# Counting-sort ranks in the by-destination pass: in-group rank moved from a TensorE product with ones to a ScalarE accumulator output, with double-buffered `picked` and `earlier` placed over `xt`

A Trainium2 kernel in raw Bass, reviewed for correctness before it was run.

## The reference

~~~python
import numpy as np
import jax
import jax.numpy as jnp
def _softmax(x, axis=-1):
    return jax.nn.softmax(x, axis=axis)
def _gelu(x):
    return jax.nn.gelu(x, approximate=True)
def _silu(x):
    return jax.nn.silu(x)
def _sigmoid(x):
    return jax.nn.sigmoid(x)
def _layernorm(x, axis=-1, eps=1e-05):
    m = jnp.mean(x, axis=axis, keepdims=True)
    v = jnp.var(x, axis=axis, keepdims=True)
    return (x - m) / jnp.sqrt(v + eps)
def _scatter_add(tgt, idx, src, axis=0):
    return tgt.at[idx].add(src)
def _segment_sum(src, seg, n):
    return jax.ops.segment_sum(src, seg, n)
kernel_name = 'mk_gnn_preln_d2_gnn_r8_c65a3f'
def setup_inputs(seed: int=0):
    np.random.seed(seed)
    _w = jnp.asarray
    def _rec_inputs():
        import jax
        import jax.numpy as jnp
        _gk = jax.random.key(seed)
        x = -0.000202 + 1 * jax.random.normal(jax.random.fold_in(_gk, 1), (12500, 128), jnp.float32)
        _s = jax.random.randint(jax.random.fold_in(_gk, 2), (100000,), 0, 12500, jnp.int32)
        _d = jax.random.randint(jax.random.fold_in(_gk, 3), (100000,), 0, 12500, jnp.int32)
        _loop = jnp.arange(12500, dtype=jnp.int32)
        src = jnp.concatenate([_s, _d, _loop])
        dst = jnp.concatenate([_d, _s, _loop])
        _o = jnp.argsort(dst, stable=True)
        src = src[_o]
        dst = dst[_o]
        edge_attr_128 = -5.16925e-05 + 1.00005 * jax.random.normal(jax.random.fold_in(_gk, 11), (212500, 128), jnp.float32)
        return (x, src, dst, edge_attr_128)
    x, src, dst, edge_attr_128 = _rec_inputs()
    def _L0_gnn_setup():
        import jax, jax.numpy as jnp
        import numpy as np
        N_NODES = 6250
        N_EDGES = 200000
        IN_F = 128
        HEADS = 4
        HEAD_DIM = 32
        NEG_SLOPE = 0.2
        key = jax.random.key(seed)
        k1, k2, k3, k4 = jax.random.split(key, 4)
        x = jax.random.normal(k1, (N_NODES, IN_F), dtype=jnp.float32)
        edge_index = jax.random.randint(k2, (2, N_EDGES), 0, N_NODES, dtype=jnp.int64)
        W = jax.random.normal(k3, (HEADS * HEAD_DIM, IN_F), dtype=jnp.float32) * (1.0 / np.sqrt(IN_F))
        a = jax.random.normal(k4, (HEADS, 2 * HEAD_DIM), dtype=jnp.float32) * (1.0 / np.sqrt(2 * HEAD_DIM))
        return {'x': x, 'edge_index': edge_index, 'W': W, 'a': a}
    _L0_gnn_all = _L0_gnn_setup()
    _L0_gnn_in = {k: v for k, v in _L0_gnn_all.items() if k in ('W', 'a')}
    del _L0_gnn_all
    def _L1_gnn_setup():
        import jax, jax.numpy as jnp
        import numpy as np
        N_NODES = 6250
        N_EDGES = 100000
        HIDDEN = 128
        key = jax.random.key(seed)
        ks = jax.random.split(key, 6)
        h = jax.random.normal(ks[0], (N_NODES, HIDDEN), dtype=jnp.float32)
        edge_indices = jax.random.randint(ks[1], (2, N_EDGES), 0, N_NODES, dtype=jnp.int64)
        edge_attr = jax.random.normal(ks[2], (N_EDGES, HIDDEN), dtype=jnp.float32)
        scale = 1.0 / np.sqrt(3 * HIDDEN)
        W_weight = jax.random.normal(ks[3], (3 * HIDDEN, HIDDEN), dtype=jnp.float32) * scale
        b_weight = jnp.zeros((HIDDEN,), dtype=jnp.float32)
        W_gate = jax.random.normal(ks[4], (3 * HIDDEN, HIDDEN), dtype=jnp.float32) * scale
        b_gate = jnp.zeros((HIDDEN,), dtype=jnp.float32)
        return {'h': h, 'edge_indices': edge_indices, 'edge_attr': edge_attr, 'W_weight': W_weight, 'b_weight': b_weight, 'W_gate': W_gate, 'b_gate': b_gate}
    _L1_gnn_all = _L1_gnn_setup()
    _L1_gnn_in = {k: v for k, v in _L1_gnn_all.items() if k in ('W_weight', 'b_weight', 'W_gate', 'b_gate')}
    del _L1_gnn_all
    return {'x': x, 'src': src, 'dst': dst, 'edge_attr_128': edge_attr_128, 'L0_gnn_W': _L0_gnn_in['W'], 'L0_gnn_a': _L0_gnn_in['a'], 'L1_gnn_W_weight': _L1_gnn_in['W_weight'], 'L1_gnn_b_weight': _L1_gnn_in['b_weight'], 'L1_gnn_W_gate': _L1_gnn_in['W_gate'], 'L1_gnn_b_gate': _L1_gnn_in['b_gate']}
def reference(x, src, dst, edge_attr_128, L0_gnn_W, L0_gnn_a, L1_gnn_W_weight, L1_gnn_b_weight, L1_gnn_W_gate, L1_gnn_b_gate):
    import jax
    import jax.numpy as jnp
    def _L0_gnn_ref(x, edge_index, W, a):
        import jax, jax.numpy as jnp
        import numpy as np
        N_NODES = 6250
        N_EDGES = 200000
        IN_F = 128
        HEADS = 4
        HEAD_DIM = 32
        NEG_SLOPE = 0.2
        N = x.shape[0]
        h = (x @ W.T).reshape(N, HEADS, HEAD_DIM)
        src, dst = (edge_index[0], edge_index[1])
        a_src = a[:, :HEAD_DIM]
        a_dst = a[:, HEAD_DIM:]
        h_src = h[src]
        h_dst = h[dst]
        att = jnp.einsum('ehd,hd->eh', h_src, a_src) + jnp.einsum('ehd,hd->eh', h_dst, a_dst)
        att = jax.nn.leaky_relu(att, negative_slope=NEG_SLOPE)
        msgs = att[..., None] * h_src
        out = jax.ops.segment_sum(msgs, dst, num_segments=N)
        return out.reshape(N, HEADS * HEAD_DIM)
    def _L1_gnn_ref(h, edge_indices, edge_attr, W_weight, b_weight, W_gate, b_gate):
        import jax, jax.numpy as jnp
        import numpy as np
        N_NODES = 6250
        N_EDGES = 100000
        HIDDEN = 128
        row = edge_indices[0]
        col = edge_indices[1]
        edge_input = jnp.concatenate([h[row], h[col], edge_attr], axis=-1)
        messages = jax.nn.relu(edge_input @ W_weight + b_weight)
        gates = jax.nn.sigmoid(edge_input @ W_gate + b_gate)
        messages = messages * gates
        h_new = jax.ops.segment_sum(messages, row, num_segments=h.shape[0])
        return h_new
    edge_index = jnp.stack([src, dst])
    h = jnp.maximum(_layernorm(x, axis=-1), 0.0)
    x = x + _L0_gnn_ref(h, edge_index, L0_gnn_W, L0_gnn_a)
    h = jnp.maximum(_layernorm(x, axis=-1), 0.0)
    x = x + _L1_gnn_ref(h, edge_index, edge_attr_128, L1_gnn_W_weight, L1_gnn_b_weight, L1_gnn_W_gate, L1_gnn_b_gate)
    return x
_drawn_inputs = setup_inputs
def setup_inputs(seed=0):
    import zlib
    import numpy as np
    out = dict(_drawn_inputs(seed))
    spreads = {'L1_gnn_b_weight': (0.0, 0.1), 'L1_gnn_b_gate': (0.0, 0.1)}
    factors = {}
    for name, (base, spread) in spreads.items():
        noise = np.random.default_rng([zlib.crc32(name.encode()), seed]).standard_normal(out[name].shape)
        drawn = base * np.exp(spread * noise) if base else spread * noise
        out[name] = jnp.asarray(drawn.astype(out[name].dtype))
    for name, factor in factors.items():
        out[name] = (out[name] * factor).astype(out[name].dtype)
    return out
~~~

## The kernel before

This version passed the check below.

Parts that the change does not touch are left out, as marked.

~~~python
from contextlib import ExitStack
import concourse.bass as bass
from concourse import mybir
P = 128
F = 128
HEADS, HD = 4, 32
J = 8
GE = J * P
U = 4
V = 8
C = 4
PN = 128
NT = C * PN
TW = F + HEADS
YW = 2 * F + 1
XU = 4
B = 32
NODES_IN_BUCKET = 16
EPS = 1e-5
SLOPE = 0.2
FAR = -8.0
H = P // 2
LOW = 512
MIDDLE = 209 * LOW
ALU = mybir.AluOpType
ACT = mybir.ActivationFunctionType
AX = mybir.AxisListType
# ... lines 28 to 30 left out
def gnn_kernel(nc, x, src, dst, edge_attr, W, a, W_weight, b_weight, W_gate, b_gate, out):
    N, E = x.shape[0], src.shape[0]
    G = -(-E // (GE * U)) * U
    PAD = N + P
    PAD_SRC = -(-N // P) * P
    FULL, REST = E // GE, E % GE
    CH = [(k, min(P, G - k)) for k in range(0, G, P)]
    PADDED = [k for k, (g0, n) in enumerate(CH) if g0 + n > FULL]
    T = -(-N // NT)
    PN_LAST = (N - (T - 1) * NT) // C
    WINDOWS = -(-N // P)
    GU, GV = G // U, G // V
    GC = G + U
    TAIL = (G + 1) * GE - E
    KH = 2 * G + 4
    ZERO = -(-N // GU // 2) * 2
# ... lines 47 to 49 left out
    with ExitStack() as ctx:
        def sb(name, shape, dt=F32):
            return ctx.enter_context(nc.sbuf_tensor(name, shape, dt))
        def sem(name):
            return ctx.enter_context(nc.semaphore(name))
        def sems(name, n):
            return [sem(f"{name}{i}") for i in range(n)]
        def dram(name, shape, dt=F32):
            return nc.dram_tensor(name, shape, dt, kind="Internal").ap()
# ... lines 59 to 75 left out
        ident_b = sb("ident_b", [P, P], BF16)
        before_b = sb("before_b", [P, 4, P], BF16)
        before_3 = sb("before_3", [B, 4, B])
        ones = sb("ones", [P, P])
        ones_b = sb("ones_b", [P, B], BF16)
        zeros = sb("zeros", [P, 2 * F])
        masks = sb("masks", [P, B], I32)
        middle = sb("middle", [P, 1])
        eps = sb("eps", [P, 1])
        less_three = sb("less_three", [P, 1])
        tail = sb("tail", [P, 4, YW])
        w0 = sb("w0", [P, F])
# ... lines 88 to 91 left out
        bias_row = sb("bias_row", [1, 2 * F])
        bias = sb("bias", [P, 2 * F])
        srcf = sb("srcf", [P, GC, J])
        dstf = sb("dstf", [P, GC, J])
        src_i = sb("src_i", [P, G + V, J], I32)
        key = sb("key", [P, GC, 2, J], BF16)
        pos = sb("pos", [P, GC, J])
        ends = sb("ends", [P, 4])
        base = sb("base", [P, G + 1])
        span = sb("span", [P, G + 1])
        start = sb("start", [P, G + 1])
# ... lines 103 to 109 left out
        total = sb("total", [P, 6, B])
        counted = sb("counted", [P, 2, KH])
        ends_of = sb("ends_of", [P, B // 4])
        start_src = sb("start_src", [P, KH])
        win_src = sb("win_src", [P, KH])
        win_src_i = sb("win_src_i", [P, KH], I32)
        run0 = sb("run0", [P, B], I32)
        run = sb("run", [P, J + 1, B], I32)
        run_parts = sb("run_parts", [P, J, B], I32)
        digits = sb("digits", [P, 2, J, B], BF16)
        hot = sb("hot", [P, U, 4 * B * J], BF16)
        hot_t = sb("hot_t", [P, 2, J, P], BF16)
        earlier = sb("earlier", [P, J, P], BF16)
        picked = sb("picked", [P, J, B])
        xt = sb("xt", [P, XU, C, F])
        stats = sb("stats", [P, XU, C, 6])
        mv = sb("mv", [P, XU, C, 2])
        std = sb("std", [P, XU, C])
        rstd = sb("rstd", [P, XU, C])
        shifts = sb("shifts", [P, XU, C])
        xn = sb("xn", [P, XU, C, F])
        ht = sb("ht", [P, 2, NT])
        t0 = sb("t0", [P, XU, C, TW])
        sd0 = sb("sd0", [P, XU, C, 3, HEADS], BF16)
        sd_rest = sb("sd_rest", [P, XU, C, HEADS])
        sidx = sb("sidx", [P, V, J], I32)
# ... lines 136 to 154 left out
        ps = ctx.enter_context(nc.psum_tensor("ps", [P, 8, 512], F32))
# ... lines 156 to 160 left out
        SCORES = F + J * B
        turned_b = ps[:, 2, :].bitcast(BF16).rearrange("p (j e) -> p j e", j=J)
        hot_r = hot[:].rearrange("p t (r b j) -> p t r b j", r=4, b=B)
        hot_j = hot[:].rearrange("p t (j r b) -> p t j r b", j=J, r=4)
        to_edge_b = to_edge[:, 0, :].bitcast(BF16)[:, 0:GE]
        ab = rows[:].rearrange("p s j f -> p s (j f)")[:, :, 0:2 * C * 2 * F].rearrange(
            "p s (h c f) -> p s h c f", h=2, c=C)
        flat_gat = gat[:].rearrange("p s f -> p (s f)")
        eat = flat_gat[:, 0:4 * 4 * P].rearrange("p (r h n) -> p r h n", r=2, h=2)
        pre = flat_gat[:, 0:2 * J * 2 * F].rearrange("p (r j f) -> p r j f", r=2, j=J)
        sig = ea[:, 0:2, :].rearrange("p r (j f) -> p r j f", j=J)
        by_src = to_node[:].rearrange("p r n -> p (r n)").rearrange("p (s u a n) -> p s u a n", s=U, u=J // 2, a=2)
        def fetched(v):
            return gat[:, v, :] if v < U else rows[:, v - U].rearrange("p j f -> p (j f)")[:, 0:J * TW]
        sums = [xn[:, k % XU, k // XU, :] for k in range(V)]
        table_of = [h % 4 for h in range(2 * V)]
        near = hot[:, :, 0:J * H].rearrange("p s (a n u) -> p s a n u", a=2, n=H)
        iota_h = hot[:, 0, J * H:J * H + J // 2 * H].rearrange("p (n u) -> p n u", n=H)
        back = hot[:, 1, J * H:J * H + U * J].rearrange("p (s j) -> p s j", s=U)
        ids = t0[:].rearrange("p s c f -> p (s c f)")[:, 0:2 * GE].bitcast(I32).rearrange("p (c e) -> p c e", c=2)
        rel_rows = tail[:].rearrange("p c f -> p (c f)")[:, 0:GE].bitcast(BF16).rearrange("p (c e) -> p c e", c=2)
        def prep_int(k):
            return rows[:, k].rearrange("p j f -> p (j f)")[:, 0:2 * GE].bitcast(I32).rearrange(
                "p (s e) -> p s e", s=2)
        def prep_real(k, s):
# ... lines 186 to 221 left out
        run_dve, digits_up = sem("run_dve"), sem("digits_up")
        equal_ps, earlier_up, places_ps, picked_up, pos_up = (
            sem("equal_ps"), sem("earlier_up"), sem("places_ps"), sem("picked_up"), sem("pos_up"))
        ea_in, bw_in = sems("ea_in", U), sems("bw_in", U)
        ea_tp, ea_t, z1_up, part_up = sem("ea_tp"), sem("ea_t"), sem("z1_up"), sem("part_up")
# ... lines 227 to 236 left out
        N_PADS, N_CONST = 1 + 2 * len(PADDED), 29 + 2 * len(PADDED)
        N_WEIGHT = 16 * (1 + 2 * HEADS + 6 + 2)
        def used(t):
            return PN_LAST if isinstance(t, int) and t == T - 1 else PN
        def node_rows(table, t):
            return table[bass.ds(t * NT, used(t) * C), :].rearrange("(p c) f -> p (c f)", c=C)
        LAST, LC = 10, N * F // P // 10
        flat_rows = rows[:].rearrange("p s j f -> p (s j f)")
# ... lines 245 to 265 left out
        def _(sp):
# ... lines 267 to 311 left out
            with sp.Fori(0, passes) as w:
                sp.wait_ge(pass_go[0], w + 1)
                sp.sem_inc(past_waits, 1)
                with sp.Fori(0, GU) as i:
# ... lines 316 to 318 left out
                    for s in range(U):
                        sp.wait_ge(expanded, U * (w * GU + i) + s + 1)
                        sp.sem_inc(past_waits, 1)
                        first = window_start(U * i + s)
                        sp.dma_start(sdw[:, s, :], score_dst[bass.ds(first, P), :]).then_inc(sdw_in[s], 16)
                sp.sem_inc(pass_done[0], 1)
            sp.wait_ge(pass_done[0], 2 * passes + 1)
# ... lines 326 to 345 left out
            def load_window(turn, g, s):
                sp.wait_ge(z1_up, 4 * (U * turn + s + 1))
                sp.sem_inc(past_waits, 1)
                first = window_start(g)
                sp.dma_start(nodes_w[:, s, :], table_b[bass.ds(first, P), :]).then_inc(bw_in[s], 16)
            def load_part(turn, g, s, n):
                load_window(turn, g, s)
# ... lines 353 to 374 left out
            def load_rows(g, s):
                sp.dma_start(rows[:, s].rearrange("p (a j) f -> p a (j f)", a=2), parts[bass.ds(g * GE, GE), :].rearrange(
                    "(a p j) f -> p a (j f)", a=2, j=J // 2)).then_inc(rows_in[s], 16)
            with sp.Fori(0, passes2) as w:
                sp.wait_ge(pass_go[2], w + 1)
                sp.sem_inc(past_waits, 1)
                with sp.Fori(0, GU) as i:
                    for s in range(U):
                        sp.wait_ge(pre_up, 2 * (U * (w * GU + i) + s + 1))
                        load_rows(U * i + s, s)
                        for side in range(2):
                            first = sp.value_load(win_src_i[0:1, bass.ds(2 * (U * i + s) + side, 1)], min_val=0, max_val=N)
                            sp.dma_start(nodes_w[side * H:(side + 1) * H, s, :], table_a[bass.ds(first, H), :]).then_inc(
                                aw_in[s], 16)
                sp.sem_inc(pass_done[2], 1)
# ... lines 390 to 403 left out
        def _(pool):
            step = [0]
            def const(ins):
                step[0] += 1
                ins.then_inc(consts, 1)
                pool.wait_ge(consts, step[0])
            const(nc.gpsimd.memset(a_diag[:], 0.0))
            for k in PADDED:
                const(nc.gpsimd.memset(prep_int(k)[:, 0, :], PAD_SRC))
                const(nc.gpsimd.memset(prep_int(k)[:, 1, :], PAD))
            const(nc.gpsimd.memset(ones[:], 1.0))
            const(nc.gpsimd.memset(ones_b[:], 1.0))
            const(nc.gpsimd.memset(eps[:], EPS))
            const(nc.gpsimd.memset(less_three[:], -3.0))
            const(nc.gpsimd.iota(iota_n[:], [[1, P]], base=0, channel_multiplier=0,
                                 allow_small_or_imprecise_dtypes=True))
            const(nc.gpsimd.iota(iota_p[:], [[0, 1]], base=0, channel_multiplier=1,
                                 allow_small_or_imprecise_dtypes=True))
            const(nc.gpsimd.iota(place[:], [[GE // 2, KH]], base=0, channel_multiplier=0,
                                 allow_small_or_imprecise_dtypes=True))
            const(nc.gpsimd.iota(dump[:], [[P, J]], base=G * GE, channel_multiplier=1,
                                 allow_small_or_imprecise_dtypes=True))
            const(nc.gpsimd.iota(dump_k[:], [[P, J]], base=G * GE - MIDDLE, channel_multiplier=1,
                                 allow_small_or_imprecise_dtypes=True))
            const(nc.gpsimd.iota(iota_m[:], [[0, 4], [1, B]], base=0, channel_multiplier=0,
                                 allow_small_or_imprecise_dtypes=True))
            const(nc.gpsimd.iota(iota_u, [[0, B], [1, J]], base=0, channel_multiplier=0,
                                 allow_small_or_imprecise_dtypes=True))
            const(nc.gpsimd.affine_select(out=ident[:], in_=ones[:], pattern=[[-1, P]], compare_op=ALU.is_equal,
                                          fill=0.0, base=0, channel_multiplier=1))
            const(nc.gpsimd.affine_select(out=before_3[:], in_=ones[0:B, :].rearrange("p (r n) -> p r n", r=4),
                                          pattern=[[0, 4], [1, B]], compare_op=ALU.is_gt, fill=0.0, base=0,
                                          channel_multiplier=-1))
            const(nc.gpsimd.memset(before_b[:], 0.0))
            const(nc.gpsimd.affine_select(out=before_b[:], in_=before_b[:], pattern=[[0, 4], [1, P]],
                                          compare_op=ALU.is_gt, fill=FAR, base=0, channel_multiplier=-1))
            for d in range(2):
                const(nc.gpsimd.tensor_copy(iota_b[:, d], iota_n[:, 0:B].unsqueeze(2).to_broadcast([P, B, J])))
            const(nc.gpsimd.tensor_copy(ident_b[:], ident[:]))
            const(nc.gpsimd.memset(zeros[:], 0.0))
            for at, n, mask, less in ((0, B, LOW - 1, LOW // 2), (B, B, 0x3FFFF - (LOW - 1), MIDDLE), (2 * B, 2 * B, 0, 0)):
                const(nc.gpsimd.memset(masks[at:at + n, :], mask))
                const(nc.gpsimd.memset(middle[at:at + n, :], float(less)))
            const(nc.gpsimd.memset(tail[:], 0.0))
            const(nc.gpsimd.memset(tail[:, :, 2 * F:2 * F + 1], float(PAD_SRC)))
            const(nc.gpsimd.memset(dstf[:, G:GC, :], float(PAD)))
            assert step[0] == N_CONST, step[0]
            pool.wait_ge(edges_in, 96 * len(CH))
# ... lines 452 to 559 left out
        def _(pe):
# ... lines 561 to 618 left out
            def spread_rel(phase, i, s):
                pick_row = ident_b[:, bass.ds(U // 2 * i + s // 2, 1)].to_broadcast([P, P])
                for h in range(2):
                    mmi = pe.matmul(spread[:, h, :], pick_row, rel_rows[:, s % 2, h * GE // 2:(h + 1) * GE // 2],
# ... lines 623 to 626 left out
            zero_b = zeros[:].bitcast(BF16)
            pe.matmul(ps[:, 0, :], zero_b[:, 0:P], zero_b[:, 0:2 * 2 * F], start=True, stop=False)
            with pe.Fori(0, GU) as i:
                for s in range(U):
                    pe.wait_ge(hist_hot, U * i + s + 1)
                    for h in range(2):
                        mmi = pe.matmul(ps[:, 0, 2 * F * h:2 * F * (h + 1)],
                                        hot_r[:, s, 0, B // 2 * h:B // 2 * (h + 1), :].rearrange("p b u -> p (b u)"),
                                        hot_r[:, s, 2].rearrange("p b u -> p (b u)"), start=False, stop=False,
                                        skip_group_check=True)
                    mmi.then_inc(hist_ps, 1)
            pe.matmul(ps[:, 0, :], zero_b[:, 0:P], zero_b[:, 0:2 * 2 * F], start=False, stop=True).then_inc(hist_ps, 1)
            pe.wait_ge(hist_up, 1)
            for h in range(2):
                mmi = pe.matmul(ps[:, 1, 0:B], same[:, h, :], hist[:, h, :], start=(h == 0), stop=(h == 1))
            mmi.then_inc(total_ps, 1)
            pe.wait_ge(first_up, 1)
            pe.matmul(ps[:, 0, 0:1], before_3[:].rearrange("p r n -> p (r n)"), total[0:B, 1, B - 1:B], start=True,
                      stop=True).then_inc(first_ps, 1)
            pe.wait_ge(counted_up, 1)
            pe.matmul(ps[:, 2, 0:KH], ones[:], counted[:, 1, :], start=True, stop=True).then_inc(counted_ps, 1)
            pe.wait_ge(windows_known, 2)
            passes = pe.value_load(passes_i[0:1, 0, 2:3], min_val=1, max_val=WINDOWS)
            def find_places(s, q):
                pe.wait_ge(earlier_up, 2 * q + 2)
                for j in range(J):
                    at = ps[:, 4, F + j * B:F + (j + 1) * B]
                    pe.matmul(at, hot_t[:, s % 2, j, :], digits[:, s % 2, j, :], start=True, stop=False)
                    mmi = pe.matmul(at, earlier[:, j, :], ones_b[:], start=False, stop=True)
                mmi.then_inc(places_ps, 1)
            def turn_keys(s, q):
                pe.wait_ge(hot_up, q + 1)
                for j in range(J):
                    twice = hot_j[:, s, j].rearrange("p r b -> p (r b)")
                    pe.transpose(turned_b[:, j, :], twice, ident_b[:]).then_inc(turned_ps, 1)
                    mmi = pe.matmul(ps[:, 7, j * B:J * B], twice,
                                    hot_j[:, s, j, 2, :].unsqueeze(1).to_broadcast([P, J - j, B]),
                                    start=(j == 0), stop=(j == J - 1), skip_group_check=True)
                mmi.then_inc(counts_ps, 1)
            def sum_messages(s, q):
                pe.wait_ge(to_node0, q + 1)
                pe.wait_ge(copied0, q + 2)
                pe.wait_ge(msgs0, q + 1)
                out_ps = ps[:, 4, 0:F]
                for j in range(J):
                    mmi = pe.matmul(out_ps, to_node[:, s % 2, j * P:(j + 1) * P],
                                    msg[:, s % 2, j * F:(j + 1) * F], start=(j == 0), stop=(j == J - 1))
                mmi.then_inc(acc_up, 1)
            def match_keys(s, q):
                pe.wait_ge(turned_sb, 2 * q + 2)
                for h in range(2):
                    pe.matmul(ps[:, 3 + 3 * h, :], ident_b[:], before_b[:].rearrange("p t n -> p (t n)"),
                              start=True, stop=False, skip_group_check=True)
                    for j in range(4 * h, 4 * h + 4):
                        mmi = pe.matmul(ps[:, 3 + 3 * h, (j % 4) * P:(j % 4 + 1) * P], hot_t[:, s % 2, j, :],
                                        hot_t[:, s % 2, j, :], start=False, stop=(j % 4 == 3), skip_group_check=True)
                    mmi.then_inc(equal_ps, 1)
            def by_dst_step(s, q, i, turn, w, first):
                if s > 0 or not first:
                    pe.wait_ge(digits_up, q)
                    turn_keys((s - 1) % U, q - 1)
                    sum_messages((s - 1) % U, q - 1)
                    if s > 1 or not first:
# ... lines 690 to 700 left out
            with pe.Fori(0, passes) as w:
# ... lines 702 to 706 left out
                with pe.Fori(0, GU - 1) as i:
                    turn = pe.snap(w * GU + i + 1)
                    for s in range(U):
                        by_dst_step(s, U * turn + s, i + 1, turn, w, False)
                q = w * G + G
                pe.wait_ge(digits_up, q)
# ... lines 713 to 732 left out
            def edge_products(s, q, f, i, turn):
# ... lines 734 to 737 left out
                for k in range(4):
                    pe.wait_ge(part_up, 4 * q + k + 1)
                    for j in range(2 * k, 2 * k + 2):
                        z = ps[:, 4 + k, (j % 2) * 2 * F:(j % 2 + 1) * 2 * F]
                        pe.matmul(z, eat[:, s % 2, j // 4, (j % 4) * P:(j % 4 + 1) * P], w_edge[:],
                                  start=True, stop=False)
                        mmi = pe.matmul(z, to_edge[:, s % 2, j * P:(j + 1) * P], nodes_w[:, s, :],
                                        start=False, stop=True)
                    mmi.then_inc(z1_up, 1)
            with pe.Fori(0, passes) as w:
# ... lines 748 to 798 left out
            with pe.Fori(0, passes2) as w:
                for s in range(U):
                    by_src_step(s, w * G + s, w * GU, True)
                with pe.Fori(0, GU - 1) as i:
                    turn = pe.snap(w * GU + i + 1)
                    for s in range(U):
                        by_src_step(s, U * turn + s, turn, False)
                add_sources(U - 1, w * G + G - 1, w * GU + GU - 1)
                for s in range(1, U):
                    sum_rows(s, w * G + G - U + s)
        @block.scalar
        def _(act):
# ... lines 811 to 818 left out
                    act.dma_start(a_diag[h * HD:(h + 1) * HD, i * HEADS + h:i * HEADS + h + 1],
                                  a[h:h + 1, i * HD:(i + 1) * HD].rearrange("o d -> d o")).then_inc(weights, 16)
            for i, b in enumerate((b_weight, b_gate)):
                act.dma_start(bias_row[:, i * F:(i + 1) * F], b.rearrange("(o f) -> o f", o=1)).then_inc(weights, 16)
            act.sem_inc(copied0, 2)
            act.sem_inc(node_xn, XU)
            act.sem_inc(copied2, 2)
            act.sem_inc(x1_st, 16)
            act.sem_inc(node_out, 1)
            act.sem_inc(a_second, 2)
            act.sem_inc(ea_t, 2)
            act.sem_inc(part_up, 4)
            act.wait_ge(consts, N_CONST)
            def ids_out():
                for k, (g0, n) in enumerate(CH):
                    for s, to in enumerate((srcf, dstf)):
                        act.wait_ge(turned, 2 * k + s + 1)
                        for h in range(2):
                            nc.scalar.activation(
                                to[:, g0:g0 + n, 4 * h:4 * h + 4].rearrange("p g j -> p j g"),
                                ps[:, 4 * k + 2 * s + h, :].rearrange("p (j g) -> p j g", j=4)[:, :, 0:n],
                                ACT.Copy).then_inc(idx_up, 1)
            def root(n, s):
                act.wait_ge(node_var, n + 1)
                nc.scalar.activation(std[0:PN, s, :], mv[0:PN, s, :, 1], ACT.Sqrt,
                                     bias=eps[0:PN, :]).then_inc(node_std, 1)
            def normalise(n, s):
                act.wait_ge(node_scales, n + 1)
                for c in range(C // 2, C):
                    ins = nc.scalar.activation(xn[0:PN, s, c, :], xt[0:PN, s, c, :], ACT.Identity,
                                               scale=rstd[0:PN, s, c:c + 1], bias=shifts[0:PN, s, c:c + 1])
                ins.then_inc(node_xn, 1)
            def turned_out(layer, t, s):
                act.wait_ge(node_tp, t + layer * T + 1)
                nc.scalar.activation(ht[:, s % 2], tp[:, 0:NT], ACT.Relu).then_inc(node_ht, 1)
            def outs(layer, t, i, s):
                act.wait_ge(t_stored[s], 32 * (i + slot_rounds(s, layer) + 1))
# ... lines 856 to 893 left out
            with act.Fori(0, passes) as w:
                act.wait_ge(pass_go[0], w + 1)
                act.sem_inc(past_waits, 1)
                with act.Fori(0, GU) as i:
                    turn = act.snap(w * GU + i)
                    for s in range(U):
                        q = U * turn + s
                        act.sem_inc(past_waits, 1)
                        first = act.value_load(win_i[0:1, bass.ds(U * i + s, 1)], min_val=0, max_val=N)
                        for h in range(2):
                            act.wait_ge(turned_ps, 8 * q + 8)
                            nc.scalar.activation(hot_t[:, s % 2, 4 * h:4 * h + 4, :], turned_b[:, 4 * h:4 * h + 4, :],
                                                 ACT.Copy).then_inc(turned_sb, 1)
                        act.wait_ge(x1_st, 16 * (q + 1))
                        act.sem_inc(past_waits, 1)
                        act.dma_start(x1w[:], x1[bass.ds(first, P), :]).then_inc(x1_in, 16)
                        for h in range(2):
                            act.wait_ge(equal_ps, 2 * q + h + 1)
                            nc.scalar.activation(earlier[:, 4 * h:4 * h + 4, :].rearrange("p j e -> p (j e)"),
                                                 ps[:, 3 + 3 * h, :], ACT.Relu, bias=less_three[:]).then_inc(earlier_up, 1)
                        act.wait_ge(copied0, q + 3)
                        act.dma_start(x1[bass.ds(first, P), :], x1o[:]).then_inc(x1_st, 16)
                act.wait_ge(x1_st, 16 * (w * G + G + 1))
                act.sem_inc(pass_done[0], 1)
            nodes(1)
            def evict_turned(s, q):
                for h in range(2):
                    act.wait_ge(ea_tp, 2 * q + h + 1)
                    nc.scalar.activation(eat[:, s % 2, h, :], ps[:, 2 + h, :], ACT.Copy).then_inc(ea_t, 1)
            def evict_rows(s, q, turn):
                act.wait_ge(placed[s], 16 * J * turn + 32)
                for k in range(4):
# ... lines 926 to 959 left out
            def count_back(s, g, round):
                act.wait_ge(rows_in[s], 16 * round + 16)
                for a in range(2):
                    ins = nc.scalar.activation(back[:, s, 4 * a:4 * a + 4],
                                               rows[:, s, 4 * a:4 * a + 4, 2 * F:2 * F + 1].rearrange("p u o -> p (u o)"),
                                               ACT.Identity, scale=-1.0, bias=win_src[:, bass.ds(2 * g + a, 1)])
                ins.then_inc(back_up, 1)
            def widen(s, q):
                act.wait_ge(sum_up, q + 1)
# ... lines 969 to 981 left out
            with act.Fori(0, passes2) as w:
# ... lines 983 to 985 left out
                for v in range(V):
                    by_src_step(v, w * G + v, v, w * GV, True, False)
                with act.Fori(0, GV - 2) as i:
                    turn = act.snap(w * GV + i + 1)
                    for v in range(V):
                        by_src_step(v, V * turn + v, V * i + V + v, turn, False, False)
                turn = act.snap(w * GV + GV - 1)
                for v in range(V):
                    by_src_step(v, V * turn + v, G - V + v, turn, False, True)
                gate(U - 1, w * G + G - 1)
                for k in range(2):
# ... lines 997 to 1000 left out
            act.sem_inc(past_waits, 1)
            for k in range(LAST):
                if k >= 6:
                    act.wait_ge(both_added, k - 5)
                act.dma_start(sums_b(k), last_rows(late, k)).then_inc(both_in[k % 6], 16)
                act.dma_start(sums_c(k), last_rows(later, k)).then_inc(both_in[k % 6], 16)
                act.dma_start(sums_d(k), last_rows(latest, k)).then_inc(both_in[k % 6], 16)
        @block.vector
        def _(dve):
            dve.sem_inc(expanded, U)
            dve.sem_inc(node_xd, XU)
            dve.sem_inc(picked_up, 2)
            dve.sem_inc(digits_up, 1)
            dve.sem_inc(z1_up, 4 * U)
            dve.sem_inc(pre_up, 2 * U)
            dve.sem_inc(z2_up, 8)
            dve.sem_inc(m_up, 2)
            dve.sem_inc(sum_up, 4)
            dve.sem_inc(near_up, 4)
            dve.sem_inc(sums_added, V - 2)
            dve.sem_inc(b_second, 2)
            for k in range(3):
                dve.sem_inc(pass_done[k], 1)
            step = [0]
            def link(ins):
                step[0] += 1
                ins.then_inc(prep_dve, 1)
                dve.wait_ge(prep_dve, step[0])
            dve.wait_ge(w_ps, 1)
            nc.vector.tensor_copy(w0t[:, 0:F], ps[:, 0, 0:F]).then_inc(w_sb, 1)
            nc.vector.tensor_copy(w0t[:, F:TW + HEADS], ps[:, 1, 0:2 * HEADS]).then_inc(w_sb, 1)
            nc.vector.tensor_copy(bias[:], ps[:, 2, 0:2 * F]).then_inc(w_sb, 1)
            def passes_of(k, spans, bits):
                link(nc.vector.tensor_reduce(span_max[:, k:k + 1], spans, AX.X, ALU.max))
                link(nc.vector.tensor_copy(passes_i[:, k, 0:1], span_max[:, k:k + 1]))
                link(nc.vector.tensor_scalar(passes_i[:, k, 1:2], passes_i[:, k, 0:1], bits, None,
# ... lines 1037 to 1039 left out
            def group_limits():
                dve.wait_ge(edges_in, 96 * len(CH))
                link(nc.vector.memset(ends[:], 0.0))
                for k, (g0, n) in enumerate(CH):
                    e = prep_int(k)[0:n, 1, :]
                    link(nc.vector.tensor_reduce(ends[0:n, k:k + 1], e, AX.X, ALU.min))
                    link(nc.vector.scalar_tensor_tensor(prep_tmp[0:n], e, float(N), e, ALU.is_lt, ALU.mult))
                    link(nc.vector.tensor_reduce(ends[0:n, 2 + k:3 + k], prep_tmp[0:n], AX.X, ALU.max))
                link(nc.vector.tensor_tensor(ends[:, 2:4], ends[:, 2:4], ends[:, 0:2], ALU.subtract))
                dve.wait_ge(consts, N_CONST)
# ... lines 1050 to 1052 left out
            def group_windows():
                dve.wait_ge(prep_ps, 1)
                link(nc.vector.memset(base[:, G:G + 1], float(N)))
                for k, (g0, n) in enumerate(CH):
                    link(nc.vector.tensor_copy(base[:, g0:g0 + n], ps[:, 4, k * P:k * P + n]))
                    link(nc.vector.tensor_copy(span[:, g0:g0 + n], ps[:, 5, k * P:k * P + n]))
                passes_of(0, span[:, 0:G], 7)
# ... lines 1060 to 1068 left out
            def take_stats(layer, t, i, s):
                n = t + layer * T
                dve.wait_ge(x_in[s], 16 * (i + slot_rounds(s, layer) + 1))
                for c in range(C):
                    ins = nc.vector.bn_stats(stats[0:PN, s, c, :], xt[0:PN, s, c, :])
                ins.then_inc(node_dve, 1)
                dve.wait_ge(node_dve, n + 1)
                dve.sem_inc(past_waits, 1)
                for c in range(C):
                    ins = nc.vector.bn_aggr(mv[0:PN, s, c, :], stats[0:PN, s, c, :])
                ins.then_inc(node_var, 1)
            def take_scales(layer, t, s):
                n = t + layer * T
# ... lines 1082 to 1086 left out
                for c in range(C // 2):
                    ins = nc.vector.tensor_scalar(xn[0:PN, s, c, :], xt[0:PN, s, c, :], mv[0:PN, s, c, 0:1],
                                                  rstd[0:PN, s, c:c + 1], ALU.subtract, ALU.mult)
                ins.then_inc(node_xd, 1)
            def node_outs(t, i, s):
                dve.wait_ge(t_stored[s], 32 * (i + slot_rounds(s, 1) + 1))
# ... lines 1093 to 1108 left out
            def nodes(layer):
                def step(i, s, ahead=3, first=False):
                    if ahead >= 2:
                        take_scales(layer, XU * i + s + 2, (s + 2) % XU)
# ... lines 1113 to 1160 left out
            def relative(phase, of_edges, g, s):
                nc.vector.tensor_scalar(rel[:, s % U, :], of_edges, win[:, bass.ds(g, 1)], None, ALU.subtract).then_inc(
                    rel_up[phase], 1)
            def by_node(to):
# ... lines 1165 to 1184 left out
            def one_hot_once(s, g):
                return nc.vector.tensor_tensor(
                    hot_r[:, s, 0:4:2], iota_b[:, 0:2], key[:, bass.ds(g, 1), :, :].rearrange(
                        "p g d j -> p (g d) j").unsqueeze(2).to_broadcast([P, 2, B, J]), ALU.is_equal)
            dve.sem_inc(hist_ps, U)
# ... lines 1190 to 1204 left out
            link(nc.vector.tensor_tensor(
                masked, ps[:, 0, :].rearrange("p (h b u) -> p h b u", h=2, b=B),
                iota_u.rearrange("p (b u) -> p b u", b=B).unsqueeze(1).to_broadcast([P, 2, B, J]), ALU.mult))
            link(nc.vector.tensor_reduce(hist[:], masked, AX.X, ALU.add))
            dve.sem_inc(hist_up, 1)
            dve.wait_ge(total_ps, 1)
# ... lines 1211 to 1225 left out
            for r in range(4):
                ins = nc.vector.tensor_copy(ends_of[r * B:(r + 1) * B, :],
                                            total[r * B:(r + 1) * B, 3, r * part:(r + 1) * part])
                ins.then_inc(prep_dve, 1)
            step[0] += 4
            dve.wait_ge(prep_dve, step[0])
# ... lines 1232 to 1242 left out
            link(nc.vector.tensor_tensor(spans, spans, start_src[:, 0:2 * G], ALU.subtract))
            passes_of(1, spans, 6)
            passes = dve.value_load(passes_i[0:1, 0, 2:3], min_val=1, max_val=WINDOWS)
            passes2 = dve.value_load(passes_i[0:1, 1, 2:3], min_val=1, max_val=2 * WINDOWS)
            link(nc.vector.tensor_copy(start[:], base[:]))
            dve.wait_ge(ids_in, 48)
            for c in range(2):
                link(nc.vector.tensor_reduce(base_row[:, c:c + 1], ids[:, c, :], AX.X, ALU.min))
            link(nc.vector.tensor_copy(start_row[:], base_row[:]))
            link(nc.vector.tensor_copy(iota_ps, iota_n[:]))
            link(nc.vector.tensor_copy(iota_m_ps, iota_m[:, 0:2].rearrange("p r n -> p (r n)")))
            def pick(s, q, g):
                nc.vector.tensor_tensor(picked[:], ps[:, 4, F:F + J * B].rearrange("p (j b) -> p j b", j=J),
                                        hot_j[:, s, :, 2, :], ALU.mult).then_inc(picked_up, 1)
                dve.wait_ge(picked_up, q + 3)
                nc.vector.tensor_reduce(pos[:, bass.ds(g, 1), :].rearrange("p g j -> p (g j)"), picked[:], AX.X,
                                        ALU.add).then_inc(pos_up, 1)
            def split_run(s, q, w):
                dve.wait_ge(run_dve, 3 * q + w + 1)
                nc.vector.tensor_tensor(run[:, 1:J + 1, :], ps[:, 7, 0:J * B].rearrange("p (j b) -> p j b", j=J),
                                        run[:, 0:1, :].to_broadcast([P, J, B]), ALU.add).then_inc(run_dve, 1)
                dve.wait_ge(run_dve, 3 * q + w + 2)
                nc.vector.tensor_tensor(run_parts[:], run[:, 0:J, :], masks[:].unsqueeze(1).to_broadcast([P, J, B]),
                                        ALU.bitwise_and).then_inc(run_dve, 1)
                dve.wait_ge(run_dve, 3 * q + w + 3)
                nc.vector.tensor_scalar(digits[:, s % 2], run_parts[:], middle[:], None, ALU.subtract).then_inc(
                    digits_up, 1)
                nc.vector.tensor_copy(run[:, 0, :], run[:, J, :]).then_inc(run_dve, 1)
            def messages(s, q, turn):
# ... lines 1272 to 1274 left out
                nc.vector.tensor_reduce(dst_score[:], ps[:, 4, SCORES:SCORES + J * 3 * HEADS].rearrange(
                    "p (j k h) -> p j h k", j=J, k=3), AX.X, ALU.add).then_inc(dve0, 1)
                dve.wait_ge(dve0, 3 * q + 1)
                nc.vector.tensor_tensor(lin[:], dst_score[:], row[:, :, F:TW], ALU.add).then_inc(dve0, 1)
# ... lines 1279 to 1314 left out
            with dve.Fori(0, passes) as w:
# ... lines 1316 to 1320 left out
                with dve.Fori(0, GV - 1) as i:
                    turn = dve.snap(w * GV + i + 1)
                    for v in range(V):
                        by_dst_step(v, V * turn + v, V * i + V + v, turn, w, False)
                q = w * G + G
                messages(V - 1, q - 1, w * GV + GV - 1)
# ... lines 1327 to 1418 left out
_INS = ["x", "src", "dst", "edge_attr_128", "L0_gnn_W", "L0_gnn_a", "L1_gnn_W_weight", "L1_gnn_b_weight",
        "L1_gnn_W_gate", "L1_gnn_b_gate"]
def kernel(**inputs):
# ... lines 1422 to 1427 left out
    for name in _INS:
        v = _np.ascontiguousarray(inputs[name])
        arrays[f"in_{name}"] = v
        args.append(nc.dram_tensor(f"in_{name}", v.shape, _mybir.dt.from_np(v.dtype), kind="ExternalInput").ap())
    shape = arrays["in_x"].shape
    args.append(nc.dram_tensor("out_x", shape, _mybir.dt.float32, kind="ExternalOutput").ap())
# ... lines 1434 to 1437 left out
~~~

## The change

The rank of an edge among equal source keys in its group of 128 was a TensorE product of the `earlier` matrix with `ones_b`. The new version turns the triangle of `before_b` round, so that the rank is a row sum, and takes that sum from the Relu eviction through `accum_out`. The sum goes into an extra column of `picked`, and the existing reduction over `picked` adds it to the bucket offset. This removes eight matmuls per group and the TensorE wait in front of `find_places`. The matrix itself is no longer needed, so its storage becomes scratch over `xt`.

~~~diff
--- before.py
+++ after.py
@@ -118,10 +118,9 @@
         run_parts = sb("run_parts", [P, J, B], I32)
         digits = sb("digits", [P, 2, J, B], BF16)
         hot = sb("hot", [P, U, 4 * B * J], BF16)
         hot_t = sb("hot_t", [P, 2, J, P], BF16)
-        earlier = sb("earlier", [P, J, P], BF16)
-        picked = sb("picked", [P, J, B])
+        picked = sb("picked", [P, 2, J, B + 1])
         xt = sb("xt", [P, XU, C, F])
         stats = sb("stats", [P, XU, C, 6])
         mv = sb("mv", [P, XU, C, 2])
         std = sb("std", [P, XU, C])
@@ -169,8 +168,9 @@
         eat = flat_gat[:, 0:4 * 4 * P].rearrange("p (r h n) -> p r h n", r=2, h=2)
         pre = flat_gat[:, 0:2 * J * 2 * F].rearrange("p (r j f) -> p r j f", r=2, j=J)
         sig = ea[:, 0:2, :].rearrange("p r (j f) -> p r j f", j=J)
         by_src = to_node[:].rearrange("p r n -> p (r n)").rearrange("p (s u a n) -> p s u a n", s=U, u=J // 2, a=2)
+        earlier = xt[:].rearrange("p s c f -> p (s c f)").bitcast(BF16)[:, 0:2 * J * P].rearrange("p (r j n) -> p r j n", r=2, j=J)
         def fetched(v):
             return gat[:, v, :] if v < U else rows[:, v - U].rearrange("p j f -> p (j f)")[:, 0:J * TW]
         sums = [xn[:, k % XU, k // XU, :] for k in range(V)]
         table_of = [h % 4 for h in range(2 * V)]
@@ -434,10 +434,10 @@
             const(nc.gpsimd.affine_select(out=before_3[:], in_=ones[0:B, :].rearrange("p (r n) -> p r n", r=4),
                                           pattern=[[0, 4], [1, B]], compare_op=ALU.is_gt, fill=0.0, base=0,
                                           channel_multiplier=-1))
             const(nc.gpsimd.memset(before_b[:], 0.0))
-            const(nc.gpsimd.affine_select(out=before_b[:], in_=before_b[:], pattern=[[0, 4], [1, P]],
-                                          compare_op=ALU.is_gt, fill=FAR, base=0, channel_multiplier=-1))
+            const(nc.gpsimd.affine_select(out=before_b[:], in_=before_b[:], pattern=[[0, 4], [-1, P]],
+                                          compare_op=ALU.is_gt, fill=FAR, base=0, channel_multiplier=1))
             for d in range(2):
                 const(nc.gpsimd.tensor_copy(iota_b[:, d], iota_n[:, 0:B].unsqueeze(2).to_broadcast([P, B, J])))
             const(nc.gpsimd.tensor_copy(ident_b[:], ident[:]))
             const(nc.gpsimd.memset(zeros[:], 0.0))
@@ -647,13 +647,11 @@
             pe.matmul(ps[:, 2, 0:KH], ones[:], counted[:, 1, :], start=True, stop=True).then_inc(counted_ps, 1)
             pe.wait_ge(windows_known, 2)
             passes = pe.value_load(passes_i[0:1, 0, 2:3], min_val=1, max_val=WINDOWS)
             def find_places(s, q):
-                pe.wait_ge(earlier_up, 2 * q + 2)
                 for j in range(J):
-                    at = ps[:, 4, F + j * B:F + (j + 1) * B]
-                    pe.matmul(at, hot_t[:, s % 2, j, :], digits[:, s % 2, j, :], start=True, stop=False)
-                    mmi = pe.matmul(at, earlier[:, j, :], ones_b[:], start=False, stop=True)
+                    mmi = pe.matmul(ps[:, 4, F + j * B:F + (j + 1) * B], hot_t[:, s % 2, j, :], digits[:, s % 2, j, :],
+                                    start=True, stop=True)
                 mmi.then_inc(places_ps, 1)
             def turn_keys(s, q):
                 pe.wait_ge(hot_up, q + 1)
                 for j in range(J):
@@ -673,8 +671,9 @@
                                     msg[:, s % 2, j * F:(j + 1) * F], start=(j == 0), stop=(j == J - 1))
                 mmi.then_inc(acc_up, 1)
             def match_keys(s, q):
                 pe.wait_ge(turned_sb, 2 * q + 2)
+                pe.wait_ge(earlier_up, 2 * q + 2)
                 for h in range(2):
                     pe.matmul(ps[:, 3 + 3 * h, :], ident_b[:], before_b[:].rearrange("p t n -> p (t n)"),
                               start=True, stop=False, skip_group_check=True)
                     for j in range(4 * h, 4 * h + 4):
@@ -827,8 +826,9 @@
             act.sem_inc(node_out, 1)
             act.sem_inc(a_second, 2)
             act.sem_inc(ea_t, 2)
             act.sem_inc(part_up, 4)
+            act.sem_inc(earlier_up, 2)
             act.wait_ge(consts, N_CONST)
             def ids_out():
                 for k, (g0, n) in enumerate(CH):
                     for s, to in enumerate((srcf, dstf)):
@@ -908,10 +908,14 @@
                         act.sem_inc(past_waits, 1)
                         act.dma_start(x1w[:], x1[bass.ds(first, P), :]).then_inc(x1_in, 16)
                         for h in range(2):
                             act.wait_ge(equal_ps, 2 * q + h + 1)
-                            nc.scalar.activation(earlier[:, 4 * h:4 * h + 4, :].rearrange("p j e -> p (j e)"),
-                                                 ps[:, 3 + 3 * h, :], ACT.Relu, bias=less_three[:]).then_inc(earlier_up, 1)
+                            act.wait_ge(pos_up, q + 1)
+                            for j in range(4 * h, 4 * h + 4):
+                                ins = nc.scalar.activation(earlier[:, s % 2, j], ps[:, 3 + 3 * h, (j % 4) * P:(j % 4 + 1) * P],
+                                                           ACT.Relu, bias=less_three[:],
+                                                           accum_out=picked[:, s % 2, j, B:B + 1])
+                            ins.then_inc(earlier_up, 1)
                         act.wait_ge(copied0, q + 3)
                         act.dma_start(x1[bass.ds(first, P), :], x1o[:]).then_inc(x1_st, 16)
                 act.wait_ge(x1_st, 16 * (w * G + G + 1))
                 act.sem_inc(pass_done[0], 1)
@@ -1009,8 +1013,9 @@
         def _(dve):
             dve.sem_inc(expanded, U)
             dve.sem_inc(node_xd, XU)
             dve.sem_inc(picked_up, 2)
+            dve.sem_inc(pos_up, 2)
             dve.sem_inc(digits_up, 1)
             dve.sem_inc(z1_up, 4 * U)
             dve.sem_inc(pre_up, 2 * U)
             dve.sem_inc(z2_up, 8)
@@ -1251,12 +1256,13 @@
             link(nc.vector.tensor_copy(start_row[:], base_row[:]))
             link(nc.vector.tensor_copy(iota_ps, iota_n[:]))
             link(nc.vector.tensor_copy(iota_m_ps, iota_m[:, 0:2].rearrange("p r n -> p (r n)")))
             def pick(s, q, g):
-                nc.vector.tensor_tensor(picked[:], ps[:, 4, F:F + J * B].rearrange("p (j b) -> p j b", j=J),
+                nc.vector.tensor_tensor(picked[:, s % 2, :, 0:B], ps[:, 4, F:F + J * B].rearrange("p (j b) -> p j b", j=J),
                                         hot_j[:, s, :, 2, :], ALU.mult).then_inc(picked_up, 1)
                 dve.wait_ge(picked_up, q + 3)
-                nc.vector.tensor_reduce(pos[:, bass.ds(g, 1), :].rearrange("p g j -> p (g j)"), picked[:], AX.X,
+                dve.wait_ge(earlier_up, 2 * q + 4)
+                nc.vector.tensor_reduce(pos[:, bass.ds(g, 1), :].rearrange("p g j -> p (g j)"), picked[:, s % 2], AX.X,
                                         ALU.add).then_inc(pos_up, 1)
             def split_run(s, q, w):
                 dve.wait_ge(run_dve, 3 * q + w + 1)
                 nc.vector.tensor_tensor(run[:, 1:J + 1, :], ps[:, 7, 0:J * B].rearrange("p (j b) -> p j b", j=J),
~~~

## The check

The check is the build for the chip, then a run in the instruction-level simulator with its race detector on. The run must end, and the outputs must be finite and agree with the reference within bounds. The ways it can end:

A. it passes
B. a data race: two accesses to the same memory (SBUF, PSUM or DRAM) that nothing orders, a PSUM bank conflict among them
C. a semaphore race: a wait that different increments can meet, or an increment or clear that is not ordered with a wait and can change what the wait sees
D. deadlock or hang: instructions wait on each other for ever, whether the build finds the cycle, the simulator stops, or the run times out
E. NaN or inf turns up in an output or on the way
F. wrong values: finite, but they differ from the reference by more than the check allows
G. a read of memory that was never written or still holds another tile's data, or an access out of bounds
H. the build refuses the kernel: no space, an operand or instruction that the hardware rules do not allow, or a check of the builder such as low-precision accumulation
I. the chip stops the program with an error

## The review, before the run

**Triangle and rank.** The old product summed `earlier[p, n]` over partitions, so it kept n > p. The new sum runs along the free dimension and needs n < p. The pattern `[-1, P]` with `channel_multiplier=1` and `is_gt` keeps p - n > 0, which is right. The match matrix `hot_t.T @ hot_t` is symmetric. Equal keys give 4, and Relu(4 - 3) = 1. One equal digit gives at most 0, and FAR = -8 always gives 0. The sums are integers below 128 in fp32, so they are exact.

The old rank was multiplied by the one-hot and the new one is added outside it. These agree if every edge has a low digit. `PAD_SRC` = 12544 appears to fall in bucket 784 of 1024, so padding edges have one too.

**`picked`.** DVE writes columns 0:B and ACT writes column B; the bytes are disjoint. The reduction over all 33 columns waits for `picked_up >= q+3` and `earlier_up >= 2*q+4`. `earlier_up` starts at 2 and gains 2 per group, so 2q+4 means both halves of group q. No column is read unwritten.

For slot reuse, `pos_up` starts at 2, so `pos_up >= q+1` means pick(q-2) has finished, the last user of slot `s % 2`. G = 208 is a multiple of 4, so parity carries over passes.

**PSUM banks 3 and 6.** ACT's reads were formerly protected by the wait in `find_places`. Now `match_keys` waits `earlier_up >= 2*q+2`, which means both halves of group q-1. After the last group TensorE no longer waits for the eviction. Its next work is node transposes that need ACT's later `node_xn`, which follows the eviction on the same engine.

**`find_places` without its wait.** It still follows `match_keys(q)`, which waits `turned_sb`, so `hot_t` is ready. The hidden `digits_up` waits are unchanged. ACT's `turned_sb` for q already follows its wait for `copied0` of q-1, so dropping the later `earlier_up` edge loses no ordering for bank 4. A single matmul with `start=True, stop=True` is a complete group.

**Deadlock.** ACT at group q waits for pick(q-2). That pick needs places and evictions of q-2, both already past. TensorE at `match_keys(q)` waits for ACT at q-1, hence pick(q-3). Both of these waits, ACT's and TensorE's, point to an older group.

**Other waits on `pos_up`.** The semaphore now starts at 2, and any hidden wait on it would pass two groups early. `pos` is apparently read in the edge phase, after `nodes(1)`. By then other DVE increments cover the last picks, since DVE completes in order.

**`earlier` over `xt`.** The view takes 2048 bf16 elements, which is exactly `xt` slots 0 and 1. Nothing reads it. At the start, node layer 0 has finished with `xt`, because TensorE consumed `node_xd` and `node_xn` before any `equal_ps`.

The end deserves the least trust. SP refills `xt` for layer 1 after `pass_done[0] >= 2*passes+1`. ACT raises that after the last `x1_st`, which follows `copied0`. The last group uses s = 3, so it writes `xt` slot 1. Its `earlier_up` is awaited only by the last pick, which may come after the last copy on DVE. In that case the order rests on ACT's own sequence up to `act.sem_inc(pass_done[0], 1)`. The Trainium skill's PSUM page says an increment on a sequencer-only instruction does not signal that earlier engine work completed. A strict detector could object; one that orders a later increment on the engine after earlier instructions will not. In time the gap is a whole DMA round trip.

**Build.** Shapes fit: [128,128] output, [128,128] PSUM input, [128,1] fp32 accumulator. SBUF use falls: 2 KiB is freed and `picked` grows by 1088 bytes. `ones_b` keeps its memset, so `N_CONST` still holds. The ScalarE tables page lists accumulator output with bf16 or fp32 and PSUM operands.

Chances: A 0.62, B 0.19, C 0.03, D 0.05, E 0.01, F 0.04, G 0.02, H 0.03, I 0.01.

Forecast: A

## The result

The version failed with a data race.

~~~text
RaceCondition: Single-core race (core 0)
WRITE(xt) without proper synchronization with prior op WRITE(xt) which is Activation instruction #2688, but this WRITE is only synchronized with Activation instructions through #2686. The current op is SDMA packets on HWDGE queue of SP (qSPDynamicHW) engines 0,1,2,3,4,5,6,7,8,9,10,11,12,13,14,15 (#419 on engine 0).
Prior Instruction I-4674 : ACT Activation wait:S[pos_up]>=R[Activation_tmp_4576] out=[dt.bfloat16@xt_set+1024:[[4096, 128], [1, 128]], dt.float32@picked_set+296:[[528, 128], [1, 1]]] in=[dt.float32@ps_set+1536:[[4096, 128], [1, 128]], dt.float32@less_three_set:[[1, 128], [1, 1]], 1, 0] func=ActivationFunctionType.Relu 
Current Instruction I-318 :  SP DMACopy out=[dt.float32@xt_set+512:[[2048, 128], [1, 512]], R64[SP_bcreg0_lo:SP_bcreg0_hi]] in=[dt.float32@x1_set:R[SP_tmp_316][[512, 128], [1, 512]], R64[SP_bcreg0_lo:SP_bcreg0_hi]] queue=qSPDynamicHW mode=Copy oob_is_err=True cce_op=AluOpType.bypass single_packet=False ant_dge_precooked=True  update:S[x_in1]+=16
~~~

## The repair

A later version passed the same check. Against the failing version:

~~~diff
--- before.py
+++ after.py
@@ -912,18 +912,19 @@
                             act.wait_ge(pos_up, q + 1)
                             for j in range(4 * h, 4 * h + 4):
                                 ins = nc.scalar.activation(earlier[:, s % 2, j], ps[:, 3 + 3 * h, (j % 4) * P:(j % 4 + 1) * P],
                                                            ACT.Relu, bias=less_three[:],
                                                            accum_out=picked[:, s % 2, j, B:B + 1])
                             ins.then_inc(earlier_up, 1)
                         act.wait_ge(copied0, q + 3)
                         act.dma_start(x1[bass.ds(first, P), :], x1o[:]).then_inc(x1_st, 16)
                 act.wait_ge(x1_st, 16 * (w * G + G + 1))
+                act.wait_ge(earlier_up, 2 * (w * G + G) + 2)
                 act.sem_inc(pass_done[0], 1)
             nodes(1)
             def evict_turned(s, q):
                 for h in range(2):
                     act.wait_ge(ea_tp, 2 * q + h + 1)
                     nc.scalar.activation(eat[:, s % 2, h, :], ps[:, 2 + h, :], ACT.Copy).then_inc(ea_t, 1)
             def evict_rows(s, q, turn):
                 act.wait_ge(placed[s], 16 * J * turn + 32)
                 for k in range(4):
~~~

## Why

**What collides.** The change puts `earlier` on the bytes of `xt`: `earlier = xt[:].rearrange("p s c f -> p (s c f)").bitcast(BF16)[:, 0:2 * J * P]`. With `J * P` = 1024, `earlier[:, 1]` covers bf16 elements 1024 to 2047. Those are fp32 elements 512 to 1023, which is exactly slot 1 of `xt`, because one slot holds `C * F` = 512.

The message names both sides.
- The prior write is an ACT Relu into `xt_set+1024` in bf16 and `picked_set+296`. One slot of `picked` is 8 · 33 = 264 elements, so 296 = 264 + 32 is slot 1, j = 0, column B. Its input `ps_set+1536` is the start of bank 3. It is therefore the first eviction, h = 0 and j = 0, of a group with odd `s`.
- The current write is SP's load of `x1` rows into `xt_set+512` with `x_in1`, a layer-1 node load into slot 1.

**What should order them.** SP waits for `pass_done[0]` to reach `2 * passes + 1`. The printed increments are one by DVE at the start, then one by SP and one by ACT per pass. ACT's increment is the standalone `act.sem_inc(pass_done[0], 1)`, attached to no activation. It says where ACT's instruction stream has got to, not that its activations have completed. Only completions that some wait has observed carry over to SP.

**The counts.** G = 208, so the last group of pass 0 is q = 207 with `s` = 3, an odd slot. `earlier_up` starts at 2, gains 2 per group, and ends at 418.
- `match_keys(207)` waits for 2·207 + 2 = 416, which covers group 206 and no more.
- `pick(207)` waits for 2·207 + 4 = 418. Within that pass it is the only printed wait that covers group 207's evictions.

ACT's own waits between the last evictions and its increment are on `copied0` and `x1_st`. As far as the printed waits go, they would carry group 207's evictions only if `pick(207)` came before the DVE work behind them. The report shows that no such chain reached SP: SP is synchronised with ACT only through #2686, and the eviction is #2688. That fits a chain through `turned_sb` of the same group, two instructions or so earlier, but the numbering is not shown.

An even slot would have been safe. Group 206 used slot 0 and is covered by the 416 wait, which fits the report naming slot 1.

In the version before, `earlier` had its own tensor, so these evictions had nothing to collide with in `xt`. The alias creates the conflict, and the last group's evictions, whose completion no wait carries to SP, leave it unordered.

**The repair.** It is one line, placed before ACT's increment: `act.wait_ge(earlier_up, 2 * (w * G + G) + 2)`. For w = 0 it waits for 418, the exact total after the pass. Each `earlier_up` increment is attached to the last activation of a half (`ins.then_inc(earlier_up, 1)`), and ScalarE runs its queue in order. So the value means that all eight evictions of every group have been written. ACT's increment of `pass_done[0]` now follows completion, and SP's load inherits that.

This is a cure: it adds the missing order and hides nothing from the check. It adds no cycle, since ACT has already issued every eviction it waits for. The repair changes nothing else. The triangle, the accumulator column, the `picked` slots and the `pos_up` counts stand as they were and passed.

**Not settled.** The position of the last `pick` and the last copy on DVE is in omitted lines. The loop trip of #2688 is inferred from the slot and the counts, not printed.

## On a chip

The order is missing on a chip too: the Trainium skill's PSUM page says that a sequencer-only increment can fire while earlier engine work is still in flight. A late Relu write landing after SP's load would corrupt `x1` rows of layer 1 with no error. The `x1` store that ACT waits for in between, at about 2 µs by the DMA page, may hide this in practice; no chip run is shown.

## The review in hindsight

The review found the place. It named slot 1, group `s` = 3, the lone wait in the last `pick`, and the bare `act.sem_inc(pass_done[0], 1)`. It then forecast A, with B at 0.19.

The step that went wrong is "A strict detector could object; one that orders a later increment on the engine after earlier instructions will not." It left open which rule holds, although the skill page it had just cited says that such an increment is no completion signal. "In time the gap is a whole DMA round trip" is an argument about duration, and the check asks for order.

The printed code also showed the rule this kernel lives by. `link` attaches an increment to the instruction and then waits for it on the same engine (`dve.wait_ge(prep_dve, step[0])`), and the constants on Pool do the same. Just before ACT's increment stands `act.wait_ge(x1_st, 16 * (w * G + G + 1))`, an explicit wait for ACT's own stores. There was no matching wait for ACT's own evictions, and that absence could be read without a run.

## What to carry to other kernels

When scratch is moved onto a buffer that a later phase refills, look at the last trip: find a wait that covers the final write's completion and follow it to the refill. A wait in the next trip covers every group except the last. A bare `sem_inc` after engine instructions does not carry their completion; wait for their semaphore at the full count first, or put the increment on the last of them where it stands for nothing else (here it also stands for ACT's stores). A long delay between the two accesses is not an order.
